# A change to a kernel

A Trainium2 kernel in raw Bass for eight cores. Each change is traced through the code before it is run; then its result is given, and at the end why.

## The inputs

From the reference program:

~~~python
kernel_name = 'mk_prb_d1_jaxref_1024_72dfa4'
~~~

The reference program's inputs, by name, type and shape, before any split over the cores:

~~~text
L0_attn_x: float32 [4, 4096, 1024]
L0_attn_qkv_w: float32 [1024, 3072]
L0_attn_qkv_b: float32 [3072]
L0_attn_rq_w: float32 [1024, 256]
L0_attn_rq_b: float32 [256]
L0_attn_rkv_w: float32 [1024, 512]
L0_attn_rkv_b: float32 [512]
L0_attn_rout_w: float32 [256, 1024]
L0_attn_rout_b: float32 [1024]
L0_attn_out_w: float32 [1024, 1024]
L0_attn_out_b: float32 [1024]
L0_attn_gl_w: float32 [64, 1]
L0_attn_gr_w: float32 [64, 1]
L0_ffn_w_gate: float32 [4096, 1024]
L0_ffn_w_up: float32 [4096, 1024]
L0_ffn_w_down: float32 [1024, 4096]
~~~

## The kernel

This version passes the check below. Parts that the changes do not touch are left out, as marked.

~~~python
import numpy as np
import ml_dtypes
from contextlib import ExitStack
import concourse.bass as bass
import concourse.mybir as mybir
from concourse.bass_utils import run_bass_kernel_spmd
from concourse.alu_op_type import AluOpType as Alu
F32 = mybir.dt.float32
BF16 = mybir.dt.bfloat16
F16 = mybir.dt.float16
I16 = mybir.dt.int16
FP8 = mybir.dt.float8e4
AFT = mybir.ActivationFunctionType
AX = mybir.AxisListType
D = 1024
S = 4096
B = 4
NH = 16
HD = 64
WIN = 128
LD = 256
LH = 4
NLAT = 64
INNER = 4096
T = 2048
NT = 16
NEG = -1.0e9
C_H = 12609024.0
H_OFF = 1536.0
EPS = 1e-5
ARENA0 = 23552
ARENA_CAP = 229376
NXB = 9
def build_nc():
    nc = bass.Bass("TRN2", target_bir_lowering=False)
    def din(name, shape, dt=F32):
        return nc.dram_tensor(name, list(shape), dt, kind="ExternalInput").ap()
# ... lines 38 to 45 left out
    wg_l = din("wg_l", [16, 128, 2048])
    wu_l = din("wu_l", [16, 128, 2048])
    wd_l = din("wd_l", [16, 128, 2048])
# ... lines 49 to 61 left out
    y = nc.dram_tensor("y", [T, D], F32, kind="ExternalOutput").ap()
    xq_scr = nc.dram_tensor("xq_scr", [NT, 128, D], BF16, kind="Internal").ap()
    attn_scr = nc.dram_tensor("attn_scr", [NT, 128, D], F32, kind="Internal").ap()
    def nbytes(shape, dt):
        size = 1 if dt == FP8 else 2 if dt in (BF16, F16) else 4
        return int(np.prod(shape[1:])) * size
    def AT(name, shape, dt, off):
        assert off % 32 == 0, (name, off)
        assert off + nbytes(shape, dt) <= ARENA_CAP - ARENA0, name
        t = nc.alloc_sbuf_tensor_at(name, list(shape), dt, offset=ARENA0 + off)
        return t.ap()
    cursor = [0]
    def NEXT(name, shape, dt):
        off = cursor[0]
        cursor[0] = (off + nbytes(shape, dt) + 31) // 32 * 32
        return AT(name, shape, dt, off)
    identb = NEXT("identb", [128, 128], BF16)
    identh = NEXT("identh", [128, 128], F16)
    sxr = NEXT("sxr", [128, NT], F32)
    gsc = NEXT("gsc", [128, NT], F32)
    usc = NEXT("usc", [128, NT], F32)
    wsc = NEXT("wsc", [128, 8], F32)
    absS = NEXT("absS", [128, 96], F32)
    stt = NEXT("stt", [128, 4], F32)
    wrow = NEXT("wrow", [128, 4], F32)
    onesf = NEXT("onesf", [128, 130], F32)
    am = NEXT("am", [128, 1], F32)
    t1 = NEXT("t1", [128, 1], F32)
    t3 = NEXT("t3", [128, 1], F32)
# ... lines 91 to 93 left out
    F0 = cursor[0]
# ... lines 95 to 102 left out
    glgr = NEXT("glgr", [128, 2, HD], F32)
    bvg = NEXT("bvg", [128, NH], F32)
    rbg = NEXT("rbg", [128, NH], F32)
    XN = NEXT("XN", [128, 17, 8, 128], BF16)
    Wqkv = NEXT("Wqkv", [128, 8, 3 * D], BF16)
    Wrq = NEXT("Wrq", [128, 8, LD], BF16)
    Wvg = NEXT("Wvg", [128, 8, NH], BF16)
    Wout = NEXT("Wout", [128, 8, D], BF16)
    RVO = NEXT("RVO", [128, 2, D], BF16)
# ... lines 112 to 118 left out
    P = NEXT("P", [128, 2, 4, 256], BF16)
    PT = NEXT("PT", [128, 2, 8, 128], BF16)
# ... lines 121 to 123 left out
    slabA = NEXT("slabA", [128, 4, 1024], F32)
# ... lines 125 to 163 left out
    pooledT = AT("pooledT", [128, 8, 64], BF16, CX0 + 6144)
    rvz = AT("rvz", [128, 2, 2, 64], BF16, CX0 + 8192)
    poolz = AT("poolz", [128, 196], BF16, CX0 + 8192 + 512)
    WG = AT("WG", [128, 8, INNER], FP8, F0)
    WU = AT("WU", [128, 8, INNER], FP8, F0 + 32768)
    WD = AT("WD", [128, 32, D], FP8, F0 + 65536)
    H = AT("H", [128, 3, INNER], F32, F0 + 98304)
    XQ = AT("XQ", [128, 4, 8, 128], BF16, F0 + 147456)
    slab = AT("slab", [128, 4, 2048], F32, F0 + 155648)
    xh = AT("xh", [128, 2, 32, 128], BF16, F0 + 155648)
    atl = AT("atl", [128, 2, D], F32, F0 + 172032)
    yb = AT("yb", [128, 2, D], F32, F0 + 180224)
    sg_sb = AT("sg_sb", [128, 2, 512], F32, F0 + 188416)
    outb = AT("outb", [128, D], F32, F0 + 192512)
    psum = nc.alloc_psum_tensor("psum", [128, 4096], F32).ap()
    pb = [psum[:, 512 * i:512 * i + 512] for i in range(8)]
    pd = psum[:, 2048:3072]
    es = ExitStack()
    def sem(name):
        return es.enter_context(nc.semaphore(name))
    def sem2(name):
        return [sem(name + "0"), sem(name + "1")]
# ... lines 186 to 189 left out
    def stage_start(e, n):
        e.wait_ge(pe_done, n)
        e.wait_ge(act_done, n)
        e.wait_ge(dve_done, n)
        e.wait_ge(pool_done, n)
    def stage_end(e, own):
        e.drain().then_inc(own, 1)
# ... lines 197 to 218 left out
    GROUPS = [list(range(0, 5))] + [list(range(a, a + 4))
                                    for a in range(5, 33, 4)]
    NG = len(GROUPS)
    def x_src(j):
        if j == 0:
            return x_halo[:, :]
        if j <= NT:
            return x_own[128 * (j - 1):128 * j, :]
        return x_other[128 * (j - 17):128 * (j - 16), :]
    def is_own(j):
        return 1 <= j <= NT
    def sp_ln(e):
# ... lines 231 to 233 left out
        for j in range(33):
# ... lines 235 to 246 left out
            if j == 8:
# ... lines 248 to 254 left out
                ]:
                    e.dma_start(out=dst, in_=src).then_inc(const_in, 16)
    def dve_ln(e):
        n = 0
        e.memset(onesf[:, 0:1], 1.0)
        e.memset(onesf[0:1, 1:130], 1.0)
        e.memset(wsc[:, :], 0.0).then_inc(ones_ready, 1)
        for g, js in enumerate(GROUPS):
            m = len(js)
# ... lines 264 to 345 left out
        def x_copy(j):
            e.wait_ge(xt_mm, j + 1)
            e.copy(XN[:, j, :, :].rearrange("p a n -> p (a n)"),
                   pb[j % 4].bitcast(BF16)).then_inc(x_evac, 1)
        def xq_copy(i):
            e.wait_ge(xqt_mm, i + 1)
            if i >= 4:
                e.wait_ge(xq_out[i % 4], 16 * (i // 4))
            e.activation(out=xqt[:, i % 4, :], in_=pb[6 + i % 2].bitcast(F16),
                         func=AFT.Copy, bias=-H_OFF).then_inc(xq_evac, 1)
# ... lines 356 to 467 left out
    ab_in = [sem("ab_in%d" % i) for i in range(4)]
    abs_done = sem("abs_done")
    abs_sum = sem("abs_sum")
    abs_tot = sem("abs_tot")
    abs_row = sem("abs_row")
    xr_in = sem2("xr_in")
    pl_evac = sem("pl_evac")
    pl_tr = sem("pl_tr")
# ... lines 476 to 487 left out
    rq_mm = sem("rq_mm")
    rq_evac = sem("rq_evac")
# ... lines 490 to 516 left out
    def s_view(p):
        return psum[:, 1024 * p:1024 * p + 1024].rearrange(
            "p (b h j) -> p h b j", b=2, h=4)
    def sp_attn(e):
        for t in range(NT):
            if t >= 2:
                e.wait_ge(o_evac, 2 * (t - 1))
            e.dma_start(out=xres[:, t % 2, :],
                        in_=x_own[128 * t:128 * t + 128, :]
                        ).then_inc(xr_in[t % 2], 16)
            for idx in range(6 * t, 6 * t + 6):
                mat, sl = divmod(idx, 32)
                src = (wg_l, wu_l, wd_l)[mat]
                if idx >= 4:
                    e.wait_ge(abs_done, idx - 3)
                e.dma_start(out=slabA[:, idx % 4, :],
                            in_=src[sl // 2, :, 1024 * (sl % 2):
                                    1024 * (sl % 2) + 1024]
                            ).then_inc(ab_in[idx % 4], 16)
    def pe_attn(e):
        def qk_chunk(bank, col, half, j):
            for oc in range(4):
                c0 = col + 512 * half + 128 * oc
                for kk in range(8):
                    inst = e.matmul(bank[:, 128 * oc:128 * oc + 128],
                                    Wqkv[:, kk, c0:c0 + 128], XN[:, j, kk, :],
                                    start=(kk == 0), stop=(kk == 7))
            return inst
        def v_chunk(bank, half, j):
            c0 = 2048 + 512 * half
            for kk in range(8):
                inst = e.matmul(bank[:, :], XN[:, j, kk, :],
                                Wqkv[:, kk, c0:c0 + 512],
                                start=(kk == 0), stop=(kk == 7))
            return inst
        def vgate_chunk(bank, j):
            for kk in range(8):
                inst = e.matmul(bank[:, 256:272], XN[:, j, kk, :],
                                Wvg[:, kk, :], start=(kk == 0),
                                stop=(kk == 7))
            return inst
        def rq_chunk(bank, j):
            for oc in range(2):
                for kk in range(8):
                    inst = e.matmul(bank[:, 128 * oc:128 * oc + 128],
                                    Wrq[:, kk, 128 * oc:128 * oc + 128],
                                    XN[:, j, kk, :], start=(kk == 0),
                                    stop=(kk == 7))
            return inst
# ... lines 566 to 585 left out
        def p_turn(t, g):
            bank = pb[4].bitcast(BF16)
            for i in range(4):
                for kc in range(2):
                    o = 128 * (2 * i + kc)
                    inst = e.transpose(bank[:, o:o + 128],
                                       P[:, g % 2, i, 128 * kc:128 * kc + 128],
                                       identb[:, :])
            inst.then_inc(t_mm, 1)
        def values(t, g):
            for i in range(4):
                h = 8 * (g // 2) + 2 * i + g % 2
                for kc in range(2):
                    inst = e.matmul(pb[5][:, 66 * i:66 * i + 66],
                                    PT[:, g % 2, 2 * i + kc, :],
                                    vext[:, (t + 1 - kc) % 3, h, :],
                                    start=(kc == 0), stop=(kc == 1))
            inst.then_inc(a_mm, 1)
        def remote(half):
            for pair in range(2):
                inst = e.matmul(pb[6 + half][:, :], lpT[:, pair, :],
                                RVO[:, pair, 512 * half:512 * half + 512],
                                start=(pair == 0), stop=(pair == 1))
            inst.then_inc(r_mm, 1)
# ... lines 610 to 613 left out
        bank = pb[4].bitcast(BF16)
# ... lines 615 to 655 left out
        for t in range(NT + 1):
# ... lines 657 to 774 left out
            if now:
# ... lines 776 to 779 left out
                if nxt:
                    rq_chunk(pb[7], t + 2)
                    vgate_chunk(pb[7], t + 2)
                for pair in range(2):
                    inst = e.matmul(pb[7][:, 272:288], lpT[:, pair, :],
                                    RVOg[:, pair, :], start=(pair == 0),
                                    stop=(pair == 1))
                inst.then_inc(rq_mm, 1)
        e.wait_ge(abs_sum, 1)
        e.matmul(pb[4][0:1, 0:3], onesf[:, 0:1], stt[:, 0:3],
                 start=True, stop=True).then_inc(abs_tot, 1)
        e.wait_ge(abs_row, 1)
        e.matmul(pb[5][:, 0:3], onesf[0:1, 1:129], wrow[0:1, 0:3],
                 start=True, stop=True).then_inc(abs_tot, 1)
    def dve_attn(e):
        def k_copy(bank, half, j):
            e.wait_ge(k_mm, 2 * j + half + 1)
            e.tensor_tensor(
                out=k_fm[:, j % 3, 4 * half:4 * half + 4, :],
                in0=bank.rearrange("p (a n) -> p a n", a=4),
                in1=qkb[:, 8 + 4 * half:12 + 4 * half].unsqueeze(
                    2).broadcast_to([128, 4, 128]),
                op=Alu.add).then_inc(k_evac, 1)
        def q_copy(bank, half, t):
            e.wait_ge(q_mm, 2 * t + half + 1)
            e.scalar_tensor_tensor(
                out=q_fm[:, t % 2, 4 * half:4 * half + 4, :],
                in0=bank.rearrange("p (a n) -> p a n", a=4), scalar=0.125,
                in1=qkb[:, 4 * half:4 * half + 4].unsqueeze(
                    2).broadcast_to([128, 4, 128]),
                op0=Alu.mult, op1=Alu.add).then_inc(q_evac, 1)
        def v_copy(bank, half, j):
            e.wait_ge(v_mm, 2 * j + half + 1)
            sl = slice(512 * half, 512 * half + 512)
            e.tensor_tensor(
                out=vext[:, j % 3, 8 * half:8 * half + 8, 0:64],
                in0=bank.rearrange("p (h d) -> p h d", h=8),
                in1=vb[:, sl].rearrange("p (h d) -> p h d", h=8),
                op=Alu.add).then_inc(v_evac, 1)
        def rq_copy(bank, n, j, q, g):
            e.wait_ge(rq_mm, n + 1)
            last = None
            if j is not None:
                last = e.tensor_tensor(out=vext[:, j % 3, :, 65],
                                       in0=bank[:, 256:272], in1=bvg[:, :],
                                       op=Alu.add)
            if g:
                last = e.tensor_tensor(out=rgl[:, :], in0=bank[:, 272:288],
                                       in1=rbg[:, :], op=Alu.add)
            if q:
                last = e.scalar_tensor_tensor(
                    out=rq_fm[:, :, :],
                    in0=bank[:, 0:256].rearrange("p (a n) -> p a n", a=2),
                    scalar=0.125, in1=rqb[:, :].unsqueeze(2).broadcast_to(
                        [128, 2, 128]), op0=Alu.mult, op1=Alu.add)
            last.then_inc(rq_evac, 1)
        def row_max(t, g):
            e.wait_ge(s_mm, 2 * t + g // 2 + 1)
            e.tensor_reduce(out=smax[:, g % 2, :], in_=s_view(g % 2),
                            axis=AX.XY, op=Alu.max,
                            negate=True).then_inc(mx_done, 1)
        def pt_copy(t, g):
            e.wait_ge(t_mm, 4 * t + g + 1)
            if 4 * t + g >= 2:
                e.wait_ge(a_mm, 4 * t + g - 1)
            e.tensor_copy(PT[:, g % 2, :, :].rearrange("p a n -> p (a n)"),
                          pb[4].bitcast(BF16)).then_inc(pt_evac, 1)
# ... lines 847 to 887 left out
        for pair in range(2):
# ... lines 889 to 896 left out
            e.tensor_reduce(
                out=zt[:, :],
                in_=obuf[:, 0, :].rearrange("p (h d) -> p h d", h=NH),
                axis=AX.X, op=Alu.add).then_inc(rvo_step, 1)
            e.wait_ge(rvo_step, 3 * pair + 2)
            e.tensor_copy(RVOg[:, pair, :], zt[:, :]).then_inc(rvo_step, 1)
        def o_copy(half, k):
            e.wait_ge(o_mm, 2 * k + half + 1)
            sl = slice(512 * half, 512 * half + 512)
            e.tensor_tensor(out=obuf[:, k % 2, sl], in0=pb[7 - half][:, :],
                            in1=xres[:, k % 2, sl],
                            op=Alu.add).then_inc(o_evac, 1)
        def r_copy(half, t):
            e.wait_ge(r_mm, 2 * t + half + 1)
            sl = slice(512 * half, 512 * half + 512)
            e.tensor_tensor(out=rem[:, sl], in0=pb[6 + half][:, :],
                            in1=routb[:, sl], op=Alu.add).then_inc(r_evac, 1)
        gs = 0
        for t in range(NT + 1):
            now = t < NT
            nxt = t + 1 < NT
            prev = t >= 1
            if prev:
                e.wait_ge(a_evac, 4 * t)
                e.reciprocal(out=rs[:, :],
                             in_=AVs[:, :, 64]).then_inc(gstep, 1)
# ... lines 923 to 938 left out
            if prev:
# ... lines 940 to 943 left out
                e.wait_ge(gstep, gs)
                e.reciprocal(out=zt[:, :], in_=et[:, :]).then_inc(gstep, 1)
                gs += 1
                e.wait_ge(gstep, gs)
# ... lines 948 to 952 left out
            if now:
                e.wait_ge(ls_mm, t + 1)
                lsc = pb[6][:, 0:256].rearrange("p (h l) -> p h l", h=4)
                e.tensor_reduce(out=lm[:, :], in_=lsc, axis=AX.X,
                                op=Alu.max).then_inc(lmx_done, 1)
                e.wait_ge(lmx_done, t + 1)
                e.tensor_tensor(out=lsf[:, :, :], in0=lsc,
# ... lines 960 to 963 left out
            if nxt:
                k_copy(pb[7], 0, t + 2)
            if prev:
                e.wait_ge(gstep, gs)
                if t >= 2:
                    e.wait_ge(mt_mm, 2 * (t - 1))
                e.tensor_tensor(
# ... lines 971 to 985 left out
            if now:
# ... lines 987 to 1008 left out
                if prev:
                    e.wait_ge(rq_mm, t + 2)
                e.tensor_copy(lpT[:, :, :].rearrange("p a n -> p (a n)"),
                              pb[4].bitcast(BF16)[:, 0:256]
# ... lines 1013 to 1020 left out
                o_copy(0, k)
                o_copy(1, k)
            if now:
                pt_copy(t, 2)
            if nxt:
                v_copy(pb[7], 0, t + 2)
            if now:
                r_copy(0, t)
                pt_copy(t, 3)
                r_copy(1, t)
            if nxt:
                v_copy(pb[6], 1, t + 2)
            if now:
                rq_copy(pb[7], t + 2, t + 2 if nxt else None, nxt, True)
        e.wait_ge(abs_done, 96)
        e.reduce_sum(stt[:, 0:1], absS[:, 0:32], axis=AX.X)
        e.reduce_sum(stt[:, 1:2], absS[:, 32:64], axis=AX.X)
        e.reduce_sum(stt[:, 2:3], absS[:, 64:96],
                     axis=AX.X).then_inc(abs_sum, 1)
        e.wait_ge(abs_tot, 1)
        e.tensor_copy(wrow[0:1, 0:3], pb[4][0:1, 0:3]).then_inc(abs_row, 1)
        e.wait_ge(abs_tot, 2)
        e.tensor_scalar(out=wsc[:, 3:6], in0=pb[5][:, 0:3],
                        scalar1=1.0 / (D * INNER), scalar2=1e-5,
                        op0=Alu.mult, op1=Alu.max).then_inc(gstep, 1)
        gs += 1
        e.wait_ge(gstep, gs)
        e.reciprocal(out=wsc[:, 0:3], in_=wsc[:, 3:6])
        e.tensor_scalar(out=gsc[:, :], in0=sxr[:, :], scalar1=wsc[:, 3:4],
                        scalar2=None, op0=Alu.mult)
        e.tensor_scalar(out=usc[:, :], in0=sxr[:, :], scalar1=wsc[:, 4:5],
                        scalar2=None, op0=Alu.mult)
    def act_attn(e):
        def slab_sum(idx):
            e.wait_ge(ab_in[idx % 4], 16 * (idx // 4 + 1))
            e.activation(out=slabA[:, idx % 4, :], in_=slabA[:, idx % 4, :],
                         func=AFT.Abs,
                         accum_out=absS[:, idx:idx + 1]).then_inc(abs_done, 1)
        def exps(t, g):
            n = 4 * t + g
            e.wait_ge(mx_done, n + 1)
            if n >= 2:
                e.wait_ge(t_mm, n - 1)
            for i in range(4):
                inst = e.activation(
                    out=P[:, g % 2, i, :].rearrange("p (b j) -> p b j", b=2),
                    in_=s_view(g % 2)[:, i, :, :], func=AFT.Exp,
                    bias=smax[:, g % 2, i:i + 1], scale=1.0)
            inst.then_inc(ex_done, 1)
        def values_copy(t, g):
            e.wait_ge(a_mm, 4 * t + g + 1)
            if g == 0 and t >= 1:
                e.wait_ge(m1_done, t)
            h0 = 8 * (g // 2) + g % 2
            e.copy(AVs[:, h0:h0 + 7:2, :],
                   pb[5][:, 0:264].rearrange("p (i c) -> p i c", i=4)
                   ).then_inc(a_evac, 1)
# ... lines 1078 to 1082 left out
        for t in range(NT + 1):
            now = t < NT
            prev = t >= 1
            if prev:
                e.wait_ge(z_gate, t)
                e.activation(out=et[:, :], in_=zt[:, :], func=AFT.Exp,
                             scale=-1.0).then_inc(e_gate, 1)
            if now:
                exps(t, 0)
                e.wait_ge(lsub, t + 1)
                e.activation(out=lsf[:, :, :], in_=lsf[:, :, :],
                             func=AFT.Exp).then_inc(lexp, 1)
                exps(t, 1)
                slab_sum(6 * t)
                values_copy(t, 0)
            if prev:
                for half in range(2):
# ... lines 1100 to 1105 left out
            if now:
                values_copy(t, 1)
                exps(t, 2)
                exps(t, 3)
                slab_sum(6 * t + 1)
                slab_sum(6 * t + 2)
                slab_sum(6 * t + 3)
                values_copy(t, 2)
                slab_sum(6 * t + 4)
                values_copy(t, 3)
                slab_sum(6 * t + 5)
    def pool_attn(e):
        for s in range(3):
            e.memset(vext[:, s, :, 64:65], 1.0)
        e.memset(rkz[:, :, :, :], 0.0)
        e.memset(rvz[:, :, :, :], 0.0).then_inc(init_ready, 1)
        for k in range(NT):
            e.wait_ge(o_evac, 2 * k + 2)
            e.dma_start(out=attn_scr[k, :, :],
                        in_=obuf[:, k % 2, :]).then_inc(o_out[k % 2], 16)
        e.wait_ge(o_out[0], 16 * 8)
        e.wait_ge(o_out[1], 16 * 8)
    GRP = 3
    slab_in = [sem("slab_in%d" % i) for i in range(4)]
    slab_round = sem("slab_round")
    slab_clip = sem("slab_clip")
    xqf_in = [sem("xqf_in%d" % i) for i in range(4)]
# ... lines 1133 to 1148 left out
    def gu_no(t, nt):
        return GRP * nt + t if t < GRP else 8 * t + nt
    def ht_no(t, g):
        return 4 * t + g
    def slab_ints(idx):
        return slab[:, idx % 4, :].bitcast(I16).rearrange(
            "p (n two) -> p n two", two=2)[:, :, 0]
    def sp_ffn(e):
        e.dma_start(out=outb[:, :], in_=outb_in[:, :]).then_inc(outb_ready, 16)
        for t in range(4):
            e.dma_start(out=XQ[:, t, :, :].rearrange("p a n -> p (a n)"),
                        in_=xq_scr[t, :, :]).then_inc(xqf_in[t], 16)
        for idx in range(48):
            mat, sl = divmod(idx, 32)
            if mat == 0:
                nt, piece = divmod(sl, 4)
                src = (wg_l, wu_l)[piece // 2][2 * nt + piece % 2, :, :]
            else:
                src = wd_l[sl, :, :]
            if idx >= 4:
                e.wait_ge(slab_clip, idx - 3)
            e.dma_start(out=slab[:, idx % 4, :],
                        in_=src).then_inc(slab_in[idx % 4], 16)
        e.wait_ge(slab_clip, 48)
        for k in range(NT):
            if k >= 2:
                e.wait_ge(fin_done, k - 1)
            e.dma_start(out=atl[:, k % 2, :],
                        in_=attn_scr[k, :, :]).then_inc(fin_in[k % 2], 16)
            t = k + 4
            if t < NT:
                e.wait_ge(u_mm, gu_no(k, 7) + 1)
                e.dma_start(out=XQ[:, t % 4, :, :].rearrange(
                    "p a n -> p (a n)"),
                    in_=xq_scr[t, :, :]).then_inc(xqf_in[t % 4], 16)
    def act_ffn(e):
        def round_slab(idx):
            mat = 2 if idx >= 32 else (idx % 4) // 2
            e.wait_ge(slab_in[idx % 4], 16 * (idx // 4 + 1))
            e.activation(out=slab_ints(idx), in_=slab[:, idx % 4, :],
                         func=AFT.Copy,
                         scale=wsc[:, mat:mat + 1]).then_inc(slab_round, 1)
        def silu(t, nt):
            i = gu_no(t, nt)
            e.wait_ge(g_mm, i + 1)
            if i >= 2:
                e.wait_ge(h_ready, i - 1)
            e.activation(out=sg_sb[:, i % 2, :], in_=pb[i % 2][:, :],
                         func=AFT.Silu,
                         scale=gsc[:, t:t + 1]).then_inc(silu_ready, 1)
        def round_h(t):
            e.wait_ge(hs_ready, t + 1)
            for g in range(4):
                hp = H[:, t % 3, 1024 * g:1024 * g + 1024]
                e.activation(out=hp, in_=hp, func=AFT.Copy,
                             scale=sh_t[:, t % 4:t % 4 + 1],
                             bias=C_H).then_inc(hround, 1)
        for idx in range(4):
            round_slab(idx)
        for nt in range(8):
            for idx in range(4 * nt + 4, 4 * nt + 8):
                round_slab(idx)
            for t in range(GRP):
                silu(t, nt)
        for idx in range(36, 48):
            round_slab(idx)
            if idx % 4 == 3:
                round_h((idx - 36) // 4)
        for t in range(GRP, NT):
            for nt in range(8):
                silu(t, nt)
                if nt == 1 and t > GRP:
                    round_h(t - 1)
        round_h(NT - 1)
    def dve_ffn(e):
        def clip_slab(idx):
            e.wait_ge(slab_round, idx + 1)
            ints = slab_ints(idx)
            if idx < 32:
                nt, piece = divmod(idx, 4)
                k0 = 4 * (piece % 2)
                dst = (WG, WU)[piece // 2][:, k0:k0 + 4,
                                           512 * nt:512 * nt + 512]
                ints = ints.rearrange("p (a n) -> p a n", a=4)
            else:
                dst = WD[:, 2 * (idx - 32):2 * (idx - 32) + 2, :]
                ints = ints.rearrange("p (a n) -> p a n", a=2)
            e.tensor_scalar(out=dst, in0=ints, scalar1=1.0, scalar2=-1.0,
                            op0=Alu.min, op1=Alu.max,
                            saturate=False).then_inc(slab_clip, 1)
        def evac_h(t, g):
            n = ht_no(t, g)
            e.wait_ge(ht_mm, n + 1)
            if g == 0 and t >= 2:
                e.wait_ge(d_mm, t - 1)
            e.tensor_scalar(
                out=xh[:, t % 2, 8 * g:8 * g + 8, :].rearrange(
                    "p a n -> p (a n)"),
                in0=pb[6 + n % 2].bitcast(F16), scalar1=H_OFF, scalar2=None,
                op0=Alu.subtract).then_inc(ht_evac, 1)
        def gated(t, nt):
            i = gu_no(t, nt)
            hp = H[:, t % 3, 512 * nt:512 * nt + 512]
            e.wait_ge(silu_ready, i + 1)
            e.wait_ge(u_mm, i + 1)
            e.scalar_tensor_tensor(
                out=hp, in0=pb[2 + i % 2][:, :], scalar=usc[:, t:t + 1],
                in1=sg_sb[:, i % 2, :], op0=Alu.mult,
                op1=Alu.mult).then_inc(h_ready, 1)
            e.wait_ge(h_ready, i + 1)
            e.reduce_max(hmax[:, 8 * t + nt:8 * t + nt + 1], hp, axis=AX.X,
                         apply_absolute_value=True).then_inc(hmax_ready, 1)
        def scales(t):
            e.wait_ge(hmax_ready, gu_no(t, 7) + 1)
            e.reduce_max(am[:, :], hmax[:, 8 * t:8 * t + 8],
                         axis=AX.X).then_inc(hs_step, 1)
            e.wait_ge(hs_step, 3 * t + 1)
            e.tensor_scalar(out=t1[:, :], in0=am[:, :], scalar1=1e-5,
                            scalar2=None, op0=Alu.max).then_inc(hs_step, 1)
            e.wait_ge(hs_step, 3 * t + 2)
            e.reciprocal(out=t3[:, :], in_=t1[:, :]).then_inc(hs_step, 1)
            e.tensor_scalar(out=dsc_t[:, t % 4:t % 4 + 1], in0=t1[:, :],
                            scalar1=wsc[:, 5:6], scalar2=1.0 / 127.0,
                            op0=Alu.mult, op1=Alu.mult)
            e.wait_ge(hs_step, 3 * t + 3)
            e.tensor_scalar(out=sh_t[:, t % 4:t % 4 + 1], in0=t3[:, :],
                            scalar1=127.0, scalar2=None,
                            op0=Alu.mult).then_inc(hs_ready, 1)
        def final(k):
            e.wait_ge(d_mm, k + 1)
            e.wait_ge(fin_bias, k + 1)
            if k >= 2:
                e.wait_ge(y_out[k % 2], 16 * (k // 2))
            e.scalar_tensor_tensor(
                out=yb[:, k % 2, :], in0=pd[:, :],
                scalar=dsc_t[:, k % 4:k % 4 + 1], in1=atl[:, k % 2, :],
                op0=Alu.mult, op1=Alu.add).then_inc(fin_done, 1)
        for idx in range(4):
            clip_slab(idx)
        for nt in range(8):
            for idx in range(4 * nt + 4, 4 * nt + 8):
                clip_slab(idx)
            for t in range(GRP):
                gated(t, nt)
        for t in range(GRP):
            scales(t)
        for idx in range(36, 48):
            clip_slab(idx)
        for t in range(GRP, NT):
            for g in range(4):
                evac_h(t - GRP, g)
# ... lines 1300 to 1309 left out
    def pe_ffn(e):
        def h_tr(t, g):
            n = ht_no(t, g)
            e.wait_ge(hround, 4 * t + g + 1)
            if n >= 2:
                e.wait_ge(ht_evac, n - 1)
            bank = pb[6 + n % 2].bitcast(F16)
            halves = H[:, t % 3, :].bitcast(F16).rearrange(
                "p (n two) -> p n two", two=2)
            for c in range(8):
                j = 1024 * g + 128 * c
                inst = e.transpose(bank[:, 128 * c:128 * c + 128],
                                   halves[:, j:j + 128, 0], identh[:, :])
            inst.then_inc(ht_mm, 1)
        def gate_up(t, nt):
            i = gu_no(t, nt)
            if i >= 2:
                e.wait_ge(silu_ready, i - 1)
                e.wait_ge(h_ready, i - 1)
            bg = pb[i % 2]
            bu = pb[2 + i % 2]
            sl = slice(512 * nt, 512 * nt + 512)
            for kk in range(8):
                gi = e.matmul(bg[:, :], XQ[:, t % 4, kk, :], WG[:, kk, sl],
                              start=(kk == 0), stop=(kk == 7))
                ui = e.matmul(bu[:, :], XQ[:, t % 4, kk, :], WU[:, kk, sl],
                              start=(kk == 0), stop=(kk == 7))
                if kk == 7:
                    gi.then_inc(g_mm, 1)
                    ui.then_inc(u_mm, 1)
        def down(k):
            e.wait_ge(ht_evac, ht_no(k, 3) + 1)
            if k >= 1:
                e.wait_ge(fin_done, k)
            for kc in range(32):
                e.matmul(pd[:, 0:512], xh[:, k % 2, kc, :], WD[:, kc, 0:512],
                         start=(kc == 0), stop=(kc == 31))
                inst = e.matmul(pd[:, 512:1024], xh[:, k % 2, kc, :],
                                WD[:, kc, 512:1024],
                                start=(kc == 0), stop=(kc == 31))
            inst.then_inc(d_mm, 1)
        for nt in range(8):
            e.wait_ge(slab_clip, 4 * nt + 4)
            for t in range(GRP):
                if nt == 0:
                    e.wait_ge(xqf_in[t], 16)
                gate_up(t, nt)
        e.wait_ge(slab_clip, 48)
        for t in range(GRP, NT):
            h_tr(t - GRP, 0)
            h_tr(t - GRP, 1)
# ... lines 1361 to 1371 left out
    def pool_ffn(e):
        e.wait_ge(outb_ready, 16)
        for k in range(NT):
            e.wait_ge(fin_in[k % 2], 16 * (k // 2 + 1))
            e.tensor_tensor(out=atl[:, k % 2, :], in0=atl[:, k % 2, :],
                            in1=outb[:, :], op=Alu.add).then_inc(fin_bias, 1)
            e.wait_ge(fin_done, k + 1)
            e.dma_start(out=y[128 * k:128 * k + 128, :],
                        in_=yb[:, k % 2, :]).then_inc(y_out[k % 2], 16)
        e.wait_ge(y_out[0], 16 * 8)
        e.wait_ge(y_out[1], 16 * 8)
    def sync_program(e):
        sp_ln(e)
        stage_start(e, 1)
        sp_attn(e)
        stage_start(e, 2)
        sp_ffn(e)
    def vector_program(e):
        dve_ln(e)
        stage_end(e, dve_done)
        stage_start(e, 1)
        dve_attn(e)
        stage_end(e, dve_done)
        stage_start(e, 2)
        dve_ffn(e)
    def scalar_program(e):
        act_ln(e)
        stage_end(e, act_done)
        stage_start(e, 1)
        act_attn(e)
        stage_end(e, act_done)
        stage_start(e, 2)
        act_ffn(e)
    def tensor_program(e):
        pe_ln(e)
        stage_end(e, pe_done)
        stage_start(e, 1)
        pe_attn(e)
        stage_end(e, pe_done)
        stage_start(e, 2)
        pe_ffn(e)
    def gpsimd_program(e):
        pool_ln(e)
        stage_end(e, pool_done)
        stage_start(e, 1)
        pool_attn(e)
        stage_end(e, pool_done)
        stage_start(e, 2)
        pool_ffn(e)
# ... lines 1421 to 1432 left out
    before = np.where(c >= r, 0.0, NEG)
# ... lines 1434 to 1468 left out
    def gate_up_slabs(m):
        t = m.T.reshape(2, 4, 128, 8, 512).transpose(3, 0, 2, 1, 4)
        return np.ascontiguousarray(t).reshape(16, 128, 2048)
    wg_l = gate_up_slabs(w_gate)
    wu_l = gate_up_slabs(w_up)
    wd_l = np.ascontiguousarray(
        w_down.T.reshape(16, 2, 128, 1024).transpose(0, 2, 1, 3)
    ).reshape(16, 128, 2048)
    def rows(b):
        return np.ascontiguousarray(np.broadcast_to(b, (128, b.size)))
    def columns(b):
        return np.ascontiguousarray(b.reshape(-1, 128).T)
# ... lines 1481 to 1513 left out
def kernel(**inputs):
    in_maps = _build_inputs(inputs)
    if _nc_cache[0] is None:
        _nc_cache[0] = build_nc()
    nc = _nc_cache[0]
    res = run_bass_kernel_spmd(nc, in_maps, core_ids=list(range(8)))
    out = np.empty((B, S, D), np.float32)
    for core in range(8):
        b, h = core // 2, core % 2
        out[b, 2048 * h:2048 * h + 2048] = res.results[core]["y"]
    return out
~~~

## The check

Each version is built for the chip and then run in the instruction-level simulator with its race detector on. The run must end, and the outputs must be finite and agree with the reference within bounds. A version can fail by a data race, a semaphore race, a deadlock, NaN or inf, wrong values, a read of memory that it has not written, or a refusal by the build. The simulator fills memory that was never written with NaN and refuses most reads of bytes that still belong to an earlier tile.

## Change 1, to the kernel above

~~~diff
--- before.py
+++ after.py
@@ -83,8 +83,7 @@
     wsc = NEXT("wsc", [128, 8], F32)
     absS = NEXT("absS", [128, 96], F32)
     stt = NEXT("stt", [128, 4], F32)
-    wrow = NEXT("wrow", [128, 4], F32)
-    onesf = NEXT("onesf", [128, 130], F32)
+    onesf = NEXT("onesf", [128, 128], F32)
     am = NEXT("am", [128, 1], F32)
     t1 = NEXT("t1", [128, 1], F32)
     t3 = NEXT("t3", [128, 1], F32)
@@ -103,6 +102,7 @@
     glgr = NEXT("glgr", [128, 2, HD], F32)
     bvg = NEXT("bvg", [128, NH], F32)
     rbg = NEXT("rbg", [128, NH], F32)
+    XN0 = cursor[0]
     XN = NEXT("XN", [128, 17, 8, 128], BF16)
     Wqkv = NEXT("Wqkv", [128, 8, 3 * D], BF16)
     Wrq = NEXT("Wrq", [128, 8, LD], BF16)
@@ -164,17 +164,19 @@
     pooledT = AT("pooledT", [128, 8, 64], BF16, CX0 + 6144)
     rvz = AT("rvz", [128, 2, 2, 64], BF16, CX0 + 8192)
     poolz = AT("poolz", [128, 196], BF16, CX0 + 8192 + 512)
-    WG = AT("WG", [128, 8, INNER], FP8, F0)
-    WU = AT("WU", [128, 8, INNER], FP8, F0 + 32768)
-    WD = AT("WD", [128, 32, D], FP8, F0 + 65536)
-    H = AT("H", [128, 3, INNER], F32, F0 + 98304)
-    XQ = AT("XQ", [128, 4, 8, 128], BF16, F0 + 147456)
-    slab = AT("slab", [128, 4, 2048], F32, F0 + 155648)
-    xh = AT("xh", [128, 2, 32, 128], BF16, F0 + 155648)
-    atl = AT("atl", [128, 2, D], F32, F0 + 172032)
-    yb = AT("yb", [128, 2, D], F32, F0 + 180224)
-    sg_sb = AT("sg_sb", [128, 2, 512], F32, F0 + 188416)
-    outb = AT("outb", [128, D], F32, F0 + 192512)
+    WD = AT("WD", [128, 32, D], FP8, XN0)
+    XQ = AT("XQ", [128, 4, 8, 128], BF16, F0)
+    assert F0 + 8192 <= XN0
+    F1 = XN0 + 34816
+    WG = AT("WG", [128, 8, 8, 512], FP8, F1)
+    WU = AT("WU", [128, 8, 8, 512], FP8, F1 + 32768)
+    H = AT("H", [128, 3, INNER], F32, F1 + 65536)
+    slab = AT("slab", [128, 8, 1024], F32, F1 + 114688)
+    xh = AT("xh", [128, 2, 32, 128], BF16, F1 + 114688)
+    atl = AT("atl", [128, 2, D], F32, F1 + 131072)
+    yb = AT("yb", [128, 2, D], F32, F1 + 139264)
+    sg_sb = AT("sg_sb", [128, 2, 512], F32, F1 + 147456)
+    outb = AT("outb", [128, D], F32, F1 + 151552)
     psum = nc.alloc_psum_tensor("psum", [128, 4096], F32).ap()
     pb = [psum[:, 512 * i:512 * i + 512] for i in range(8)]
     pd = psum[:, 2048:3072]
@@ -256,8 +258,7 @@
                     e.dma_start(out=dst, in_=src).then_inc(const_in, 16)
     def dve_ln(e):
         n = 0
-        e.memset(onesf[:, 0:1], 1.0)
-        e.memset(onesf[0:1, 1:130], 1.0)
+        e.memset(onesf[:, :], 1.0)
         e.memset(wsc[:, :], 0.0).then_inc(ones_ready, 1)
         for g, js in enumerate(GROUPS):
             m = len(js)
@@ -469,7 +470,9 @@
     abs_done = sem("abs_done")
     abs_sum = sem("abs_sum")
     abs_tot = sem("abs_tot")
-    abs_row = sem("abs_row")
+    wd_scale = sem("wd_scale")
+    wd_round = sem("wd_round")
+    wd_clip = sem("wd_clip")
     xr_in = sem2("xr_in")
     pl_evac = sem("pl_evac")
     pl_tr = sem("pl_tr")
@@ -517,6 +520,16 @@
     def s_view(p):
         return psum[:, 1024 * p:1024 * p + 1024].rearrange(
             "p (b h j) -> p h b j", b=2, h=4)
+    SPLIT = [(8, 0)] * 6 + [(4, 4)] * 7 + [(8, 0), (4, 4), (8, 0)]
+    ABS0 = [sum(a for a, c in SPLIT[:t]) for t in range(NT + 1)]
+    CNV0 = [sum(c for a, c in SPLIT[:t]) for t in range(NT + 1)]
+    assert ABS0[NT] == 96 and CNV0[NT] == 32
+    def half_slab(m, sl):
+        src = (wd_l, wg_l, wu_l)[m]
+        return src[sl // 2, :, 1024 * (sl % 2):1024 * (sl % 2) + 1024]
+    def slab_ints(buf):
+        return buf.bitcast(I16).rearrange(
+            "p (n two) -> p n two", two=2)[:, :, 0]
     def sp_attn(e):
         for t in range(NT):
             if t >= 2:
@@ -524,15 +537,20 @@
             e.dma_start(out=xres[:, t % 2, :],
                         in_=x_own[128 * t:128 * t + 128, :]
                         ).then_inc(xr_in[t % 2], 16)
-            for idx in range(6 * t, 6 * t + 6):
-                mat, sl = divmod(idx, 32)
-                src = (wg_l, wu_l, wd_l)[mat]
-                if idx >= 4:
-                    e.wait_ge(abs_done, idx - 3)
-                e.dma_start(out=slabA[:, idx % 4, :],
-                            in_=src[sl // 2, :, 1024 * (sl % 2):
-                                    1024 * (sl % 2) + 1024]
-                            ).then_inc(ab_in[idx % 4], 16)
+            for p in range(8 * t, 8 * t + 8):
+                if p >= 4:
+                    u, k = divmod(p - 4, 8)
+                    if k < SPLIT[u][0]:
+                        e.wait_ge(abs_done, ABS0[u] + k + 1)
+                    else:
+                        e.wait_ge(wd_clip, CNV0[u] + k - SPLIT[u][0] + 1)
+                k = p - 8 * t
+                if k < SPLIT[t][0]:
+                    m, sl = divmod(ABS0[t] + k, 32)
+                else:
+                    m, sl = 0, CNV0[t] + k - SPLIT[t][0]
+                e.dma_start(out=slabA[:, p % 4, :], in_=half_slab(m, sl)
+                            ).then_inc(ab_in[p % 4], 16)
     def pe_attn(e):
         def qk_chunk(bank, col, half, j):
             for oc in range(4):
@@ -780,16 +798,17 @@
                 if nxt:
                     rq_chunk(pb[7], t + 2)
                     vgate_chunk(pb[7], t + 2)
+                if t == 5:
+                    e.wait_ge(abs_sum, 1)
+                    e.matmul(pb[7][:, 288:289], onesf[:, :], stt[:, 0:1],
+                             start=True, stop=True)
                 for pair in range(2):
                     inst = e.matmul(pb[7][:, 272:288], lpT[:, pair, :],
                                     RVOg[:, pair, :], start=(pair == 0),
                                     stop=(pair == 1))
                 inst.then_inc(rq_mm, 1)
-        e.wait_ge(abs_sum, 1)
-        e.matmul(pb[4][0:1, 0:3], onesf[:, 0:1], stt[:, 0:3],
-                 start=True, stop=True).then_inc(abs_tot, 1)
-        e.wait_ge(abs_row, 1)
-        e.matmul(pb[5][:, 0:3], onesf[0:1, 1:129], wrow[0:1, 0:3],
+        e.wait_ge(abs_sum, 2)
+        e.matmul(pb[4][:, 0:2], onesf[:, :], stt[:, 1:3],
                  start=True, stop=True).then_inc(abs_tot, 1)
     def dve_attn(e):
         def k_copy(bank, half, j):
@@ -823,6 +842,10 @@
                 last = e.tensor_tensor(out=vext[:, j % 3, :, 65],
                                        in0=bank[:, 256:272], in1=bvg[:, :],
                                        op=Alu.add)
+            if n == 7:
+                e.tensor_scalar(out=wsc[:, 3:4], in0=bank[:, 288:289],
+                                scalar1=1.0 / (D * INNER), scalar2=1e-5,
+                                op0=Alu.mult, op1=Alu.max)
             if g:
                 last = e.tensor_tensor(out=rgl[:, :], in0=bank[:, 272:288],
                                        in1=rbg[:, :], op=Alu.add)
@@ -833,6 +856,10 @@
                     scalar=0.125, in1=rqb[:, :].unsqueeze(2).broadcast_to(
                         [128, 2, 128]), op0=Alu.mult, op1=Alu.add)
             last.then_inc(rq_evac, 1)
+            if n == 7:
+                e.wait_ge(rq_evac, n + 1)
+                e.reciprocal(out=wsc[:, 0:1],
+                             in_=wsc[:, 3:4]).then_inc(wd_scale, 1)
         def row_max(t, g):
             e.wait_ge(s_mm, 2 * t + g // 2 + 1)
             e.tensor_reduce(out=smax[:, g % 2, :], in_=s_view(g % 2),
@@ -911,11 +938,26 @@
             sl = slice(512 * half, 512 * half + 512)
             e.tensor_tensor(out=rem[:, sl], in0=pb[6 + half][:, :],
                             in1=routb[:, sl], op=Alu.add).then_inc(r_evac, 1)
+        def wd_clips(t, k0, k1):
+            for k in range(k0, min(k1, SPLIT[t][1])):
+                c = CNV0[t] + k
+                p = 8 * t + SPLIT[t][0] + k
+                e.wait_ge(rq_mm, c // 2 + 1)
+                e.wait_ge(wd_round, c + 1)
+                e.tensor_scalar(out=WD[:, c, :],
+                                in0=slab_ints(slabA[:, p % 4, :]),
+                                scalar1=1.0, scalar2=-1.0, op0=Alu.min,
+                                op1=Alu.max, saturate=False
+                                ).then_inc(wd_clip, 1)
         gs = 0
         for t in range(NT + 1):
             now = t < NT
             nxt = t + 1 < NT
             prev = t >= 1
+            if t == 5:
+                e.wait_ge(abs_done, 32)
+                e.reduce_sum(stt[:, 0:1], absS[:, 0:32],
+                             axis=AX.X).then_inc(abs_sum, 1)
             if prev:
                 e.wait_ge(a_evac, 4 * t)
                 e.reciprocal(out=rs[:, :],
@@ -1021,10 +1063,12 @@
                 o_copy(0, k)
                 o_copy(1, k)
             if now:
+                wd_clips(t, 0, 2)
                 pt_copy(t, 2)
             if nxt:
                 v_copy(pb[7], 0, t + 2)
             if now:
+                wd_clips(t, 2, 3)
                 r_copy(0, t)
                 pt_copy(t, 3)
                 r_copy(1, t)
@@ -1032,30 +1076,36 @@
                 v_copy(pb[6], 1, t + 2)
             if now:
                 rq_copy(pb[7], t + 2, t + 2 if nxt else None, nxt, True)
+                wd_clips(t, 3, 4)
         e.wait_ge(abs_done, 96)
-        e.reduce_sum(stt[:, 0:1], absS[:, 0:32], axis=AX.X)
         e.reduce_sum(stt[:, 1:2], absS[:, 32:64], axis=AX.X)
         e.reduce_sum(stt[:, 2:3], absS[:, 64:96],
                      axis=AX.X).then_inc(abs_sum, 1)
         e.wait_ge(abs_tot, 1)
-        e.tensor_copy(wrow[0:1, 0:3], pb[4][0:1, 0:3]).then_inc(abs_row, 1)
-        e.wait_ge(abs_tot, 2)
-        e.tensor_scalar(out=wsc[:, 3:6], in0=pb[5][:, 0:3],
+        e.tensor_scalar(out=wsc[:, 4:6], in0=pb[4][:, 0:2],
                         scalar1=1.0 / (D * INNER), scalar2=1e-5,
                         op0=Alu.mult, op1=Alu.max).then_inc(gstep, 1)
         gs += 1
         e.wait_ge(gstep, gs)
-        e.reciprocal(out=wsc[:, 0:3], in_=wsc[:, 3:6])
-        e.tensor_scalar(out=gsc[:, :], in0=sxr[:, :], scalar1=wsc[:, 3:4],
+        e.reciprocal(out=wsc[:, 1:3], in_=wsc[:, 4:6])
+        e.tensor_scalar(out=gsc[:, :], in0=sxr[:, :], scalar1=wsc[:, 4:5],
                         scalar2=None, op0=Alu.mult)
-        e.tensor_scalar(out=usc[:, :], in0=sxr[:, :], scalar1=wsc[:, 4:5],
+        e.tensor_scalar(out=usc[:, :], in0=sxr[:, :], scalar1=wsc[:, 5:6],
                         scalar2=None, op0=Alu.mult)
     def act_attn(e):
-        def slab_sum(idx):
-            e.wait_ge(ab_in[idx % 4], 16 * (idx // 4 + 1))
-            e.activation(out=slabA[:, idx % 4, :], in_=slabA[:, idx % 4, :],
-                         func=AFT.Abs,
-                         accum_out=absS[:, idx:idx + 1]).then_inc(abs_done, 1)
+        def piece(t, k):
+            p = 8 * t + k
+            buf = slabA[:, p % 4, :]
+            e.wait_ge(ab_in[p % 4], 16 * (p // 4 + 1))
+            if k < SPLIT[t][0]:
+                idx = ABS0[t] + k
+                e.activation(out=buf, in_=buf, func=AFT.Abs,
+                             accum_out=absS[:, idx:idx + 1]
+                             ).then_inc(abs_done, 1)
+            else:
+                e.wait_ge(wd_scale, 1)
+                e.activation(out=slab_ints(buf), in_=buf, func=AFT.Copy,
+                             scale=wsc[:, 0:1]).then_inc(wd_round, 1)
         def exps(t, g):
             n = 4 * t + g
             e.wait_ge(mx_done, n + 1)
@@ -1093,7 +1143,8 @@
                 e.activation(out=lsf[:, :, :], in_=lsf[:, :, :],
                              func=AFT.Exp).then_inc(lexp, 1)
                 exps(t, 1)
-                slab_sum(6 * t)
+                piece(t, 0)
+                piece(t, 1)
                 values_copy(t, 0)
             if prev:
                 for half in range(2):
@@ -1107,13 +1158,14 @@
                 values_copy(t, 1)
                 exps(t, 2)
                 exps(t, 3)
-                slab_sum(6 * t + 1)
-                slab_sum(6 * t + 2)
-                slab_sum(6 * t + 3)
+                piece(t, 2)
+                piece(t, 3)
+                piece(t, 4)
                 values_copy(t, 2)
-                slab_sum(6 * t + 4)
+                piece(t, 5)
                 values_copy(t, 3)
-                slab_sum(6 * t + 5)
+                piece(t, 6)
+                piece(t, 7)
     def pool_attn(e):
         for s in range(3):
             e.memset(vext[:, s, :, 64:65], 1.0)
@@ -1126,7 +1178,7 @@
         e.wait_ge(o_out[0], 16 * 8)
         e.wait_ge(o_out[1], 16 * 8)
     GRP = 3
-    slab_in = [sem("slab_in%d" % i) for i in range(4)]
+    slab_in = [sem("slab_in%d" % i) for i in range(8)]
     slab_round = sem("slab_round")
     slab_clip = sem("slab_clip")
     xqf_in = [sem("xqf_in%d" % i) for i in range(4)]
@@ -1150,26 +1202,19 @@
         return GRP * nt + t if t < GRP else 8 * t + nt
     def ht_no(t, g):
         return 4 * t + g
-    def slab_ints(idx):
-        return slab[:, idx % 4, :].bitcast(I16).rearrange(
-            "p (n two) -> p n two", two=2)[:, :, 0]
     def sp_ffn(e):
         e.dma_start(out=outb[:, :], in_=outb_in[:, :]).then_inc(outb_ready, 16)
         for t in range(4):
             e.dma_start(out=XQ[:, t, :, :].rearrange("p a n -> p (a n)"),
                         in_=xq_scr[t, :, :]).then_inc(xqf_in[t], 16)
-        for idx in range(48):
-            mat, sl = divmod(idx, 32)
-            if mat == 0:
-                nt, piece = divmod(sl, 4)
-                src = (wg_l, wu_l)[piece // 2][2 * nt + piece % 2, :, :]
-            else:
-                src = wd_l[sl, :, :]
-            if idx >= 4:
-                e.wait_ge(slab_clip, idx - 3)
-            e.dma_start(out=slab[:, idx % 4, :],
-                        in_=src).then_inc(slab_in[idx % 4], 16)
-        e.wait_ge(slab_clip, 48)
+        for idx in range(64):
+            nt, q = divmod(idx, 8)
+            if idx >= 8:
+                e.wait_ge(slab_clip, idx - 7)
+            e.dma_start(out=slab[:, idx % 8, :],
+                        in_=half_slab(1 + q // 4, 4 * nt + q % 4)
+                        ).then_inc(slab_in[idx % 8], 16)
+        e.wait_ge(slab_clip, 64)
         for k in range(NT):
             if k >= 2:
                 e.wait_ge(fin_done, k - 1)
@@ -1183,11 +1228,12 @@
                     in_=xq_scr[t, :, :]).then_inc(xqf_in[t % 4], 16)
     def act_ffn(e):
         def round_slab(idx):
-            mat = 2 if idx >= 32 else (idx % 4) // 2
-            e.wait_ge(slab_in[idx % 4], 16 * (idx // 4 + 1))
-            e.activation(out=slab_ints(idx), in_=slab[:, idx % 4, :],
-                         func=AFT.Copy,
-                         scale=wsc[:, mat:mat + 1]).then_inc(slab_round, 1)
+            buf = slab[:, idx % 8, :]
+            e.wait_ge(slab_in[idx % 8], 16 * (idx // 8 + 1))
+            e.activation(out=slab_ints(buf), in_=buf, func=AFT.Copy,
+                         scale=wsc[:, 1 + (idx % 8) // 4:
+                                   2 + (idx % 8) // 4]
+                         ).then_inc(slab_round, 1)
         def silu(t, nt):
             i = gu_no(t, nt)
             e.wait_ge(g_mm, i + 1)
@@ -1203,17 +1249,16 @@
                 e.activation(out=hp, in_=hp, func=AFT.Copy,
                              scale=sh_t[:, t % 4:t % 4 + 1],
                              bias=C_H).then_inc(hround, 1)
-        for idx in range(4):
+        for idx in range(8):
             round_slab(idx)
         for nt in range(8):
-            for idx in range(4 * nt + 4, 4 * nt + 8):
-                round_slab(idx)
             for t in range(GRP):
+                if nt < 7:
+                    for q in range(8 * t // 3, 8 * (t + 1) // 3):
+                        round_slab(8 * nt + 8 + q)
                 silu(t, nt)
-        for idx in range(36, 48):
-            round_slab(idx)
-            if idx % 4 == 3:
-                round_h((idx - 36) // 4)
+        for t in range(GRP):
+            round_h(t)
         for t in range(GRP, NT):
             for nt in range(8):
                 silu(t, nt)
@@ -1223,19 +1268,14 @@
     def dve_ffn(e):
         def clip_slab(idx):
             e.wait_ge(slab_round, idx + 1)
-            ints = slab_ints(idx)
-            if idx < 32:
-                nt, piece = divmod(idx, 4)
-                k0 = 4 * (piece % 2)
-                dst = (WG, WU)[piece // 2][:, k0:k0 + 4,
-                                           512 * nt:512 * nt + 512]
-                ints = ints.rearrange("p (a n) -> p a n", a=4)
-            else:
-                dst = WD[:, 2 * (idx - 32):2 * (idx - 32) + 2, :]
-                ints = ints.rearrange("p (a n) -> p a n", a=2)
-            e.tensor_scalar(out=dst, in0=ints, scalar1=1.0, scalar2=-1.0,
-                            op0=Alu.min, op1=Alu.max,
-                            saturate=False).then_inc(slab_clip, 1)
+            nt, q = divmod(idx, 8)
+            k0 = 2 * (q % 4)
+            e.tensor_scalar(
+                out=(WG, WU)[q // 4][:, nt, k0:k0 + 2, :],
+                in0=slab_ints(slab[:, idx % 8, :]).rearrange(
+                    "p (a n) -> p a n", a=2), scalar1=1.0, scalar2=-1.0,
+                op0=Alu.min, op1=Alu.max, saturate=False
+                ).then_inc(slab_clip, 1)
         def evac_h(t, g):
             n = ht_no(t, g)
             e.wait_ge(ht_mm, n + 1)
@@ -1268,7 +1308,7 @@
             e.wait_ge(hs_step, 3 * t + 2)
             e.reciprocal(out=t3[:, :], in_=t1[:, :]).then_inc(hs_step, 1)
             e.tensor_scalar(out=dsc_t[:, t % 4:t % 4 + 1], in0=t1[:, :],
-                            scalar1=wsc[:, 5:6], scalar2=1.0 / 127.0,
+                            scalar1=wsc[:, 3:4], scalar2=1.0 / 127.0,
                             op0=Alu.mult, op1=Alu.mult)
             e.wait_ge(hs_step, 3 * t + 3)
             e.tensor_scalar(out=sh_t[:, t % 4:t % 4 + 1], in0=t3[:, :],
@@ -1283,17 +1323,16 @@
                 out=yb[:, k % 2, :], in0=pd[:, :],
                 scalar=dsc_t[:, k % 4:k % 4 + 1], in1=atl[:, k % 2, :],
                 op0=Alu.mult, op1=Alu.add).then_inc(fin_done, 1)
-        for idx in range(4):
+        for idx in range(8):
             clip_slab(idx)
         for nt in range(8):
-            for idx in range(4 * nt + 4, 4 * nt + 8):
-                clip_slab(idx)
             for t in range(GRP):
+                if nt < 7:
+                    for q in range(8 * t // 3, 8 * (t + 1) // 3):
+                        clip_slab(8 * nt + 8 + q)
                 gated(t, nt)
         for t in range(GRP):
             scales(t)
-        for idx in range(36, 48):
-            clip_slab(idx)
         for t in range(GRP, NT):
             for g in range(4):
                 evac_h(t - GRP, g)
@@ -1328,11 +1367,10 @@
                 e.wait_ge(h_ready, i - 1)
             bg = pb[i % 2]
             bu = pb[2 + i % 2]
-            sl = slice(512 * nt, 512 * nt + 512)
             for kk in range(8):
-                gi = e.matmul(bg[:, :], XQ[:, t % 4, kk, :], WG[:, kk, sl],
+                gi = e.matmul(bg[:, :], XQ[:, t % 4, kk, :], WG[:, nt, kk, :],
                               start=(kk == 0), stop=(kk == 7))
-                ui = e.matmul(bu[:, :], XQ[:, t % 4, kk, :], WU[:, kk, sl],
+                ui = e.matmul(bu[:, :], XQ[:, t % 4, kk, :], WU[:, nt, kk, :],
                               start=(kk == 0), stop=(kk == 7))
                 if kk == 7:
                     gi.then_inc(g_mm, 1)
@@ -1349,12 +1387,11 @@
                                 start=(kc == 0), stop=(kc == 31))
             inst.then_inc(d_mm, 1)
         for nt in range(8):
-            e.wait_ge(slab_clip, 4 * nt + 4)
+            e.wait_ge(slab_clip, 8 * nt + 8)
             for t in range(GRP):
                 if nt == 0:
                     e.wait_ge(xqf_in[t], 16)
                 gate_up(t, nt)
-        e.wait_ge(slab_clip, 48)
         for t in range(GRP, NT):
             h_tr(t - GRP, 0)
             h_tr(t - GRP, 1)
~~~

### Trace

1. Hunks in order.
- `wrow` goes, and `onesf` becomes [128,128]. `XN0` is recorded.
- The FFN arena is re-laid: `WD` on `XN`'s bytes, `XQ` at `F0`, the rest from `F1 = XN0 + 34816`.
- `onesf` is memset whole.
- `abs_row` is replaced by `wd_scale`, `wd_round` and `wd_clip`.
- `SPLIT`, `ABS0`, `CNV0` and `half_slab` are new, and `slab_ints` now takes a buffer.
- `sp_attn` loads 8 pieces per turn into 4 `slabA` slots.
- `pe_attn` adds an fp32 matmul into `pb[7][:, 288:289]` at t=5; the tail has one matmul.
- `rq_copy` at n=7 writes `wsc` columns 3 and 0.
- `wd_clips` is added to the DVE turn, and an early `reduce_sum` at t=5.
- The tail's scale columns are renumbered.
- `act_attn` replaces `slab_sum` by `piece`.
- The FFN uses 64 half slabs in 8 slots, with new `WG`/`WU` shapes and clip thresholds.

2. Space. `outb` ends at F1+155648, that is F0 + (XN0−F0) + 190464. The size of XN0−F0 depends on lines 95 to 102, which are left out, so neither the 8192-byte assert nor the cap can be totalled. The printed `F0` part shrinks by 64 bytes (`wrow` 32, `onesf` 544 to 512).

3. Scale columns. `half_slab` orders (wd, wg, wu), so idx 0..31 is wd, 32..63 wg and 64..95 wu. `stt` columns 0, 1, 2 match. Means land in `wsc` 3, 4, 5 and reciprocals in 0, 1, 2. `gsc` takes 4, `usc` takes 5, `dsc_t` takes 3, and `round_slab` takes 1 or 2. All agree.

4. SPLIT counts. Abs: 6·8 + 7·4 + 8 + 4 + 8 = 96. Converts: 28 + 4 = 32. Both asserts hold. `ABS0[4]` = 32, `ABS0[6]` = 48, `CNV0[6]` = 0, `CNV0[14]` = 28.

5. Does `WD` overwrite live `XN`? `WD[:, c, :]` covers XN0+1024c, inside `XN` slot j = c//2 (2048 bytes each). The clip waits `rq_mm >= c//2 + 1`. `rq_copy` is called with n = t+2 for slot t+2, so count j+1 means the `rq`/`vgate` chunks of slot j have finished. These close the turn, after the k, q and v chunks of that slot, and matmuls complete in program order. At t=12, c=27 needs 14, which turn 11 supplies; at t=14, c=31 needs 16, which turn 13 supplies. The printed readers are covered and no wait points forward.

6. The t=5 matmul. `start=True` clears the bits of bank 7 but not its data, as the Trainium skill's PSUM page says. The rq and vgate groups are already complete, and the gate group that follows opens with its own `start`. Column 288 is outside 0..287. `abs_sum` reaches 1 after `abs_done` 32, which ACT supplies by `piece(3, 7)`; DVE asks at the head of turn 5. No cycle arises there.

7. `wd_scale`. At n=7 (turn 5) the mean is written to `wsc[:, 3:4]`, a later DVE instruction increments `rq_evac` to 8, DVE waits for 8, then the reciprocal increments `wd_scale`. ACT first asks for it at `piece(6, 4)`, a turn later. The scale is in place.

8. `slabA` recycling. For p=52 (t=6, k=4), p−4=48 gives u=6, k=0: `abs_done >= 49`. For p=56, p−4=52 gives u=6, k=4: `wd_clip >= 1`. Each slot waits for its own previous user.

9. Does the DVE place of `wd_clips` agree with ACT's place of `piece`? Turn 6 is the first converting turn, `SPLIT[6]` = (4,4), so pieces 0..3 are sums and pieces 4..7 are converts with c = 0..3. ACT's order in that turn is `exps(t, 2)`, `exps(t, 3)`, `piece(t, 2)`, `piece(t, 3)`, `piece(t, 4)`, `values_copy(t, 2)`, `piece(t, 5)`, `values_copy(t, 3)`, `piece(t, 6)`, `piece(t, 7)`. Hence `wd_round` is 1 before `values_copy(6, 2)`, and 2 only after it.

10. DVE's order is `wd_clips(t, 0, 2)` and then `pt_copy(t, 2)`. The call covers k=0 and k=1, that is c=0 and c=1 on pieces 4 and 5. For c=1, `e.wait_ge(wd_round, c + 1)` asks for 2. DVE stops there until ACT has passed `values_copy(6, 2)`.

11. What does `values_copy(6, 2)` need? `e.wait_ge(a_mm, 4 * t + g + 1)` is 27. `a_mm` is incremented once per `values` call, so 27 is `values(6, 2)`, whose stationary operand is `PT[:, 0, ...]` for group 26. The only printed producer of that data is `pt_copy(6, 2)`, issued on DVE after the stopped wait. The PE wait on `pt_evac` is in lines left out, yet `pt_evac` has no other purpose visible than to release that read. The values need the copy in any case.

12. Can something break the ring? DVE executes its stream in order, so `pt_copy(6, 2)` cannot overtake the wait; ACT likewise cannot reach `piece(6, 5)` before `values_copy(6, 2)`. `wd_round` has no incrementer other than `piece`. The ring is DVE on `wd_round` 2, ACT on `a_mm` 27, PE on `pt_evac` 27, DVE. No timing dissolves it. The same shape recurs: `wd_clips(t, 2, 3)` needs `piece(t, 6)`, behind `values_copy(t, 3)`, which needs `pt_copy(t, 3)`, placed later on DVE. Turns 0 to 5 have `SPLIT[t][1]` = 0, so the loop body is empty there and they run through.

13. FFN briefly. Slot idx%8 waits `slab_clip >= idx−7`, and `WG[:, nt, k0:k0+2, :]` takes 1024 integers as 2×512. PE's `8 * nt + 8` is met by clips issued in group nt−1. `round_h(0..2)` follows the last GRP `silu`, while DVE's `scales` follow `gated`. These hold, but lie after the stop.

14. Weighing. The wd data path, scales and slots trace clean. The wait placement of step 10 closes a three-engine ring in turn 6 on every schedule, before any output exists. Possible faults in unseen lines (arena total, another use of `onesf` or `wsc`) are only possibilities. The forecast is a hang in the attention stage at t=6.

Verdict before the run: it deadlocks (chance of passing: 4 in 100).

### Result

The version deadlocked.

~~~text
DeadlockException: Deadlock detected!
simulate(): machine quiescent with 5 timeline(s) still parked — deadlock:
  Core 0: DVE waits for ACT, ACT waits for PE, PE waits for DVE.
  Core 0: DVE is stuck at I-1642 (EventSemaphore, just before kernel.py:947): wd_round (Sem146) is 1 and must be >= 2. ACT I-4191 (Activation, kernel.py:1107) would add 1, but comes 4 instructions after I-4187, where ACT is stuck; 30 more instructions would add to it.
  Core 0: ACT is stuck at I-4187 (EventSemaphore, just before kernel.py:1125): a_mm (Sem171) is 26 and must be >= 27. PE I-8443 (Matmult, kernel.py:617) would add 1, but comes 17 instructions after I-8426, where PE is stuck; 37 more instructions would add to it.
  Core 0: PE is stuck at I-8426 (EventSemaphore, just before kernel.py:609): pt_evac (Sem170) is 26 and must be >= 27. DVE I-1646 (TensorCopy, kernel.py:872) would add 1, but comes 4 instructions after I-1642, where DVE is stuck; 37 more instructions would add to it.
  Core 0: PL is stuck at I-15703 (EventSemaphore, just before kernel.py:1176): o_evac (Sem191) is 12 and must be >= 14. DVE I-1724 (TensorTensor, kernel.py:933) would add 1, but comes 82 instructions after I-1642, where DVE is stuck; 19 more instructions would add to it.
  Core 0: SP is stuck at I-367 (EventSemaphore, just before kernel.py:552): wd_clip (Sem147) is 1 and must be >= 2. DVE I-1643 (TensorScalarPtr, kernel.py:947) would add 1, but comes 1 instruction after I-1642, where DVE is stuck; 30 more instructions would add to it.
~~~

## Trying a fix

Steps 10 to 12 found it. DVE holds at `wd_round` 1 of 2, ACT at `a_mm` 26 of 27 and PE at `pt_evac` 26 of 27. The slip recurs in `wd_clips(t, 2, 3)`. With ACT's order kept, the repair must place each clip behind the `pt_copy` its `piece` needs; the turn's end is enough.

~~~diff
--- before.py
+++ after.py
@@ -1064,10 +1064,9 @@
                 o_copy(1, k)
             if now:
-                wd_clips(t, 0, 2)
+                wd_clips(t, 0, 1)
                 pt_copy(t, 2)
             if nxt:
                 v_copy(pb[7], 0, t + 2)
             if now:
-                wd_clips(t, 2, 3)
                 r_copy(0, t)
                 pt_copy(t, 3)
@@ -1077,5 +1076,5 @@
             if now:
                 rq_copy(pb[7], t + 2, t + 2 if nxt else None, nxt, True)
-                wd_clips(t, 3, 4)
+                wd_clips(t, 1, 4)
         e.wait_ge(abs_done, 96)
         e.reduce_sum(stt[:, 1:2], absS[:, 32:64], axis=AX.X)
~~~

Clip 0 needs only `piece(t, 4)`, ahead of `values_copy(t, 2)`. Clips 1 to 3 now follow both copies. Their wait reaches no further into PE's stream than the next turn's old `a_evac` wait, and the later pieces need only loads released by this turn's sums. All 32 clips keep their order, and SP asks for them only in the next turn. Space is unchanged. The main risk is a race or wrong value in the FFN stage, which the hang hid; steps 3 and 13 trace it clean. Chance of passing: 90 in 100.

The patched version passed the check.

The run confirms the new order, and the check found no second fault behind the ring; the patched version was not run on a chip. It cures the ring but orders more than needed for clip 1, whose piece, of the turn's last two `values_copy` calls, waits only for `values_copy(t, 2)` and so for `pt_copy(t, 2)`, yet which now also follows `pt_copy(t, 3)`, `r_copy(1, t)` and `rq_copy`. Clip 2 had to move behind `pt_copy(t, 3)`; whether it could stand ahead of `r_copy(1, t)` rests on PE's order in lines left out. "Clip 0 needs only `piece(t, 4)`" is false: it also waits for `rq_mm`. "need only loads" omits `wd_scale`. No hunk was tested alone.

## Why change 1 failed

The rule comes from code and message: a wait blocks everything after it on its engine. Before the change, `slab_sum` needed only its load, SP reused slots on `abs_done`, and DVE asked for sums after the turns. The Trainium skill calls the ScalarE and VectorE queues strict FIFO and lists unsatisfiable semaphore waits as a cause of hangs, so a chip would hang too (not run).

The trace in hindsight. The forecast was right. Steps 9 to 12 decided it: ACT's order around `values_copy(6, 2)`, DVE's order around `pt_copy(6, 2)`, and the counts they give.

One clause is false, in step 11: that `pt_evac` has no visible purpose but to release the read of `PT`. `pt_copy` also empties `pb[4]`, which the next `p_turn` rewrites. The message puts PE's wait just before line 609, which is the `e.transpose` of `p_turn` (line 591 before the change, moved down by 18). So PE stands ahead of `p_turn(6, 3)`, and the last matmul of `values(6, 2)` comes 17 instructions later. The ring is the same, since PE runs in order and the wait still needs `pt_copy(6, 2)`.

Step 11 inferred the PE wait from left-out lines; the message confirms one, at the place just named. Step 12's recurrence at `wd_clips(t, 2, 3)` is not shown by the run, but follows from the printed order; the patched version no longer has that call. Step 2 left the arena total open; the build completing settles that it fits. In step 13, "group nt−1" holds from nt=1 on; for nt=0 the eight clips before the loop meet PE's wait. The FFN claims of step 13 were not reached in the failing run; the patched version keeps those lines and passed in the simulator.

To carry over. When a change threads new producer and consumer work into in-order engine streams, check that each new wait's producer does not sit behind a wait which needs, directly or through other engines, something the consumer issues later.
